# Attention-times-value product in the chunked scan: wider first pass over two PSUM banks, a merged three-bank PSUM tensor, and the waits and vector adds around it

A Trainium2 kernel in raw Bass, reviewed for correctness before it was run.

## The reference

~~~python
import numpy as np
import jax
import jax.numpy as jnp
def _softmax(x, axis=-1):
    return jax.nn.softmax(x, axis=axis)
def _gelu(x):
    return jax.nn.gelu(x, approximate=True)
def _silu(x):
    return jax.nn.silu(x)
def _sigmoid(x):
    return jax.nn.sigmoid(x)
def _layernorm(x, axis=-1, eps=1e-05):
    m = jnp.mean(x, axis=axis, keepdims=True)
    v = jnp.var(x, axis=axis, keepdims=True)
    return (x - m) / jnp.sqrt(v + eps)
def _scatter_add(tgt, idx, src, axis=0):
    return tgt.at[idx].add(src)
def _segment_sum(src, seg, n):
    return jax.ops.segment_sum(src, seg, n)
kernel_name = 'mk_seq_preln_d1_jaxref_r4_c3c013'
def setup_inputs(seed: int=0):
    np.random.seed(seed)
    _w = jnp.asarray
    def _L0_attn_setup():
        import jax, jax.numpy as jnp
        import numpy as np
        B, T, C = (4, 512, 512)
        H = 32
        N = C // H
        N_LAYER = 12
        LAYER_ID = 6
        EPS = 1e-05 * 144
        key = jax.random.key(seed)
        ks = jax.random.split(key, 8)
        r01 = LAYER_ID / N_LAYER
        r1a0 = 1.0 - LAYER_ID / N_LAYER
        ddd = jnp.arange(C, dtype=jnp.float32) / C
        time_maa_k = (ddd ** r1a0).reshape(1, 1, C)
        time_maa_v = time_maa_k + 0.3 * r01
        time_maa_r = (ddd ** (0.5 * r1a0)).reshape(1, 1, C)
        time_maa_g = time_maa_r
        h = jnp.arange(H, dtype=jnp.float32) / (H - 1)
        time_decay = (-6.0 + 5.0 * h ** (0.7 + 0.3 * r01)).reshape(H, 1)
        zigzag = (((jnp.arange(H) + 1) % 3).astype(jnp.float32) - 1.0) * 0.1
        time_faaaa = (r01 * (1.0 - h) + zigzag).reshape(H, 1)
        def W(k):
            return jax.random.normal(k, (C, C), dtype=jnp.float32) * 0.02
        return {'x': jax.random.normal(ks[0], (B, T, C), dtype=jnp.float32), 'time_maa_k': time_maa_k, 'time_maa_v': time_maa_v, 'time_maa_r': time_maa_r, 'time_maa_g': time_maa_g, 'time_decay': time_decay, 'time_faaaa': time_faaaa, 'Wr': W(ks[1]), 'Wk': W(ks[2]), 'Wv': W(ks[3]), 'Wg': W(ks[4]), 'Wo': W(ks[5]), 'gamma': jnp.ones((C,), jnp.float32), 'beta': jnp.zeros((C,), jnp.float32)}
    _L0_attn_in = _L0_attn_setup()
    def _L0_ffn_setup():
        import jax, jax.numpy as jnp
        import numpy as np
        key = jax.random.key(seed)
        k1, k2, k3, k4, k5 = jax.random.split(key, 5)
        B, L, H, N = (2, 512, 512, 2048)
        x = jax.random.normal(k1, (B, L, H), dtype=jnp.float32)
        W0 = jax.random.normal(k2, (N, H), dtype=jnp.float32) * (1.0 / np.sqrt(H))
        bias0 = jax.random.normal(k3, (N,), dtype=jnp.float32) * 0.02
        W1 = jax.random.normal(k4, (H, N), dtype=jnp.float32) * (1.0 / np.sqrt(N))
        bias1 = jax.random.normal(k5, (H,), dtype=jnp.float32) * 0.02
        return {'x': x, 'W0': W0, 'bias0': bias0, 'W1': W1, 'bias1': bias1}
    _L0_ffn_in = _L0_ffn_setup()
    _d = {'L0_attn_x': _L0_attn_in['x'], 'L0_attn_time_maa_k': _L0_attn_in['time_maa_k'], 'L0_attn_time_maa_v': _L0_attn_in['time_maa_v'], 'L0_attn_time_maa_r': _L0_attn_in['time_maa_r'], 'L0_attn_time_maa_g': _L0_attn_in['time_maa_g'], 'L0_attn_time_decay': _L0_attn_in['time_decay'], 'L0_attn_time_faaaa': _L0_attn_in['time_faaaa'], 'L0_attn_Wr': _L0_attn_in['Wr'], 'L0_attn_Wk': _L0_attn_in['Wk'], 'L0_attn_Wv': _L0_attn_in['Wv'], 'L0_attn_Wg': _L0_attn_in['Wg'], 'L0_attn_Wo': _L0_attn_in['Wo'], 'L0_attn_gamma': _L0_attn_in['gamma'], 'L0_attn_beta': _L0_attn_in['beta'], 'L0_ffn_W0': _L0_ffn_in['W0'], 'L0_ffn_bias0': _L0_ffn_in['bias0'], 'L0_ffn_W1': _L0_ffn_in['W1'], 'L0_ffn_bias1': _L0_ffn_in['bias1']}
    _x0 = _d['L0_attn_x']
    _d['L0_attn_x'] = jax.random.normal(jax.random.fold_in(jax.random.key(seed), 1), (4, 2048, 512), dtype=_x0.dtype)
    del _x0
    return _d
def reference(L0_attn_x, L0_attn_time_maa_k, L0_attn_time_maa_v, L0_attn_time_maa_r, L0_attn_time_maa_g, L0_attn_time_decay, L0_attn_time_faaaa, L0_attn_Wr, L0_attn_Wk, L0_attn_Wv, L0_attn_Wg, L0_attn_Wo, L0_attn_gamma, L0_attn_beta, L0_ffn_W0, L0_ffn_bias0, L0_ffn_W1, L0_ffn_bias1):
    def _L0_attn_ref(x, time_maa_k, time_maa_v, time_maa_r, time_maa_g, time_decay, time_faaaa, Wr, Wk, Wv, Wg, Wo, gamma, beta):
        import jax, jax.numpy as jnp
        import numpy as np
        B, T, C = (4, 512, 512)
        H = 32
        N = C // H
        N_LAYER = 12
        LAYER_ID = 6
        EPS = 1e-05 * 144
        B, T, C = x.shape
        Hh = time_decay.shape[0]
        Nn = C // Hh
        Q = 64 if T % 64 == 0 else 128 if T % 128 == 0 else T
        nC = T // Q
        xx = jnp.pad(x, ((0, 0), (1, 0), (0, 0)))[:, :T] - x
        xk = x + xx * time_maa_k
        xv = x + xx * time_maa_v
        xr = x + xx * time_maa_r
        xg = x + xx * time_maa_g
        r = (xr @ Wr.T).reshape(B, T, Hh, Nn).transpose(0, 2, 1, 3)
        k = (xk @ Wk.T).reshape(B, T, Hh, Nn).transpose(0, 2, 3, 1)
        v = (xv @ Wv.T).reshape(B, T, Hh, Nn).transpose(0, 2, 1, 3)
        g = jax.nn.silu(xg @ Wg.T)
        w = jnp.exp(-jnp.exp(time_decay))
        u = time_faaaa
        ws = (w ** Q).reshape(1, Hh, 1, 1)
        qa = jnp.arange(Q)
        wk = (w ** (Q - 1 - qa)[None, :]).reshape(1, Hh, 1, Q)
        wb = (w ** qa[None, :]).reshape(1, Hh, Q, 1)
        i = qa[:, None]
        j = qa[None, :]
        pw = w.reshape(Hh, 1, 1) ** jnp.maximum(i - j - 1, 0)[None]
        w_mat = jnp.where(i > j, pw, jnp.where(i == j, u.reshape(Hh, 1, 1), jnp.zeros((), x.dtype))).reshape(1, Hh, Q, Q)
        rr = r.reshape(B, Hh, nC, Q, Nn).transpose(2, 0, 1, 3, 4)
        kk = k.reshape(B, Hh, Nn, nC, Q).transpose(3, 0, 1, 2, 4)
        vv = v.reshape(B, Hh, nC, Q, Nn).transpose(2, 0, 1, 3, 4)
        def step(state, inp):
            rc, kc, vc = inp
            att = rc @ kc * w_mat
            yc = att @ vc + rc @ state * wb
            new_state = ws * state + kc * wk @ vc
            return (new_state, yc)
        state0 = jnp.zeros((B, Hh, Nn, Nn), x.dtype)
        _, ys = jax.lax.scan(step, state0, (rr, kk, vv))
        y = ys.transpose(1, 0, 3, 2, 4).reshape(B, T, Hh, Nn)
        mu = jnp.mean(y, axis=-1, keepdims=True)
        var = jnp.mean(jnp.square(y - mu), axis=-1, keepdims=True)
        yn = ((y - mu) / jnp.sqrt(var + EPS)).reshape(B, T, C) * gamma + beta
        out = yn * g @ Wo.T
        return out
    def _L0_ffn_ref(x, W0, bias0, W1, bias1):
        import jax, jax.numpy as jnp
        import numpy as np
        B, L, H = x.shape
        X = x.reshape(-1, H).astype(jnp.float16)
        D = jnp.dot(X.astype(jnp.float32), W0.T) + bias0
        D = jax.nn.gelu(D, approximate=False).astype(jnp.float16)
        E = jnp.dot(D.astype(jnp.float32), W1.T) + bias1
        return E.astype(jnp.float16).reshape(B, L, H)
    x = L0_attn_x
    x = x + _L0_attn_ref(_layernorm(x, axis=-1), L0_attn_time_maa_k, L0_attn_time_maa_v, L0_attn_time_maa_r, L0_attn_time_maa_g, L0_attn_time_decay, L0_attn_time_faaaa, L0_attn_Wr, L0_attn_Wk, L0_attn_Wv, L0_attn_Wg, L0_attn_Wo, L0_attn_gamma, L0_attn_beta)
    x = x + _L0_ffn_ref(_layernorm(x, axis=-1), L0_ffn_W0, L0_ffn_bias0, L0_ffn_W1, L0_ffn_bias1)
    return x
_drawn_inputs = setup_inputs
def setup_inputs(seed=0):
    import zlib
    import numpy as np
    out = dict(_drawn_inputs(seed))
    spreads = {'L0_attn_gamma': (1.0, 0.6), 'L0_attn_beta': (0.0, 0.8)}
    factors = {'L0_attn_time_faaaa': 8.0, 'L0_ffn_bias0': 4.946, 'L0_ffn_bias1': 3.532}
    for name, (base, spread) in spreads.items():
        noise = np.random.default_rng([zlib.crc32(name.encode()), seed]).standard_normal(out[name].shape)
        drawn = base * np.exp(spread * noise) if base else spread * noise
        out[name] = jnp.asarray(drawn.astype(out[name].dtype))
    for name, factor in factors.items():
        out[name] = (out[name] * factor).astype(out[name].dtype)
    return out
~~~

## The kernel before

This version passed the check below.

Parts that the change does not touch are left out, as marked.

~~~python
from contextlib import ExitStack
import numpy as np
import concourse.bass as bass
from concourse import mybir
F32, F16, I32 = mybir.dt.float32, mybir.dt.float16, mybir.dt.int32
ALU = mybir.AluOpType
ACT = mybir.ActivationFunctionType
AX = mybir.AxisListType
P = 128
C = 512
H, N = 32, 16
G = C // P
HID = 2048
Q = 64
BT, NT = 256, 2
NCH = BT // Q
T = 2048
NH = HID // P
UNITS = 16
RING = 5
LN_EPS = 1e-5
GN_EPS = 1e-5 * 144
KS = 2.0 ** 10
ATT_S = 2.0 ** -5
STATE_S = 2.0 ** -7
YG_S = 2.0 ** -1
EXP_BITS = 0x7F800000
RSQRT_MAGIC = 0x5F3759DF
def due(count):
    return not isinstance(count, int) or count > 0
RSQRT_STEPS = 11
# ... lines 32 to 45 left out
PASSES = ((0, 0), (0, 1), (1, 0))
STACK_PER = 16 * 3
K_, R_, V_, G_, O_ = range(5)
ORDER = (K_, R_, V_, G_, O_)
PIECES = 8
PREPARED_AT = (("R1", "V0", "V1", "G0", "sc1", "G1", "sc2", "sc3"),
               ("V0", "V1", "X1", "G0", "sc1", "G1", "sc2", "sc3"))
SQRT_BIAS = 0x1FC00000
POW2_PER = 7
def piece(n, place):
    return PIECES * n + PREPARED_AT[n].index(place) if n < 2 and place in PREPARED_AT[n] else None
def rows(t):
    return slice(P * t, P * t + P)
def by_head(ap):
    return ap.rearrange("p (h d) -> p h d", h=H)
def program(nc, ctx, a, consts, x, out, wd, nb):
    def sb(name, shape, dt=F32, own=ctx):
        return own.enter_context(nc.sbuf_tensor(name, shape, dt))
    def ps(name, shape, dt=F32):
        return ctx.enter_context(nc.psum_tensor(name, shape, dt))
    def sem(name):
        return ctx.enter_context(nc.semaphore(name))
# ... lines 68 to 74 left out
    WT = sb("WT", [P, 5, 2, G, C], F16)
# ... lines 76 to 79 left out
    f_most = sb("f_most", [P, 1])
    ring = sb("ring", [P, RING, 2, 2 * C], F16)
    hT = sb("hT", [P, NH, BT], F16)
    x1 = sb("x1", [P, 2, NT, C])
    maa = sb("maa", [P, 4, G])
# ... lines 85 to 92 left out
    bet = sb("bet", [P, G])
    gn_eps = sb("gn_eps", [P, 1])
    half_rho_g = sb("half_rho_g", [P, 1])
    out_scale = sb("out_scale", [P, 1])
    b0 = sb("b0", [P, NH])
    b1 = sb("b1", [P, C])
    xa = sb("xa", [P, NT, C])
    bn = sb("bn", [P, NT, 6])
    mv = sb("mv", [P, NT, 2])
    ln_a, ln_r, ln_t, ln_n = (sb(f"ln_{c}", [P, NT]) for c in "artn")
    xnT = sb("xnT", [P, G, BT + 1])
    dx = sb("dx", [P, G, BT])
    mixf = sb("mixf", [P, 2, G, BT])
    mix = sb("mix", [P, 2, 2, G, BT], F16)
    B = ps("B", [P, C])
    T16 = ps("T", [P, 2 * C], F16)
    T32 = T16[:, :].bitcast(F32)
    s_ident, s_const, s_maa, s_tin, s_b = (sem(f"s_{v}") for v in ("ident", "const", "maa", "tin", "b"))
    s_xa, s_st, s_kx, s_rx = (sem(f"s_{v}") for v in ("xa", "st", "kx", "rx"))
    s_raw = [sem(f"s_raw{t}") for t in range(PIECES)]
    s_stash = [sem(f"s_stash{t}") for t in range(PIECES)]
    s_psq, s_pm, s_pall, s_pscl, s_ptr, s_phi, s_plo = (
        sem(f"s_{v}") for v in ("psq", "pm", "pall", "pscl", "ptr", "phi", "plo"))
    s_xr = [sem(f"s_xr{t}") for t in range(2)]
    s_vbd = [sem(f"s_vbd{t}") for t in range(NT)]
    s_w = [sem(f"s_w{t}") for t in range(RING)]
    s_e0, s_n, s_x, s_t = (sem(f"s_{v}") for v in ("e0", "n", "x", "t"))
    s_bn, s_ln, s_xn, s_X, s_xT, s_carry, s_dx, s_mix, s_mh, s_ml = (
        sem(f"s_{v}") for v in ("bn", "ln", "xn", "X", "xT", "carry", "dx", "mix", "mh", "ml"))
    s_pK, s_pR, s_pG, s_pV, s_kh, s_kl, s_rh, s_rl = (
        sem(f"s_{v}") for v in ("pK", "pR", "pG", "pV", "kh", "kl", "rh", "rl"))
    s_vh, s_vl, s_vw, s_vwh, s_vwl, s_kN, s_tg, s_gT = (
        sem(f"s_{v}") for v in ("vh", "vl", "vw", "vwh", "vwl", "kN", "tg", "gT"))
    s_sc, s_am, s_ah, s_al, s_av, s_in, s_kv, s_km, s_S, s_wsf, s_Sh, s_Sl, s_yi, s_y = (
        sem(f"s_{v}") for v in ("sc", "am", "ah", "al", "av", "in", "kv", "km", "S", "wsf", "Sh", "Sl", "yi", "y"))
    s_sq, s_gs, s_gn, s_yn, s_yT, s_af, s_yg, s_ygh, s_ygl, s_Wo, s_x1, s_zero = (
        sem(f"s_{v}") for v in ("sq", "gs", "gn", "yn", "yT", "af", "yg", "ygh", "ygl", "Wo", "x1", "zero"))
    s_fbn, s_fln, s_xh, s_fx, s_up, s_h, s_dn, s_e, s_o = (
        sem(f"s_{v}") for v in ("fbn", "fln", "xh", "fx", "up", "h", "dn", "e", "o"))
    LN_STEPS = 2 * NT + 2 + RSQRT_STEPS
    LN_PER, GN_PER = 2 + RSQRT_STEPS, 1 + RSQRT_STEPS
    def dve_ln(eng, n, k):
        if k < NT:
            if k == 0:
                eng.wait_ge(s_xa, 16 * (n + 1))
            eng.bn_stats(bn[:, k, :], xa[:, k, :]).then_inc(s_bn, 1)
        elif k < 2 * NT:
            t = k - NT
            eng.wait_ge(s_bn, 2 * NT * n + t + 1)
            eng.bn_aggr(mv[:, t, :], bn[:, t, :]).then_inc(s_bn, 1)
        elif k == 2 * NT:
            eng.wait_ge(s_bn, 2 * NT * (n + 1))
            eng.tensor_scalar(ln_a[:, :], mv[:, :, 1], LN_EPS, None, ALU.add).then_inc(s_ln, 1)
        elif k <= 2 * NT + RSQRT_STEPS:
            at = LN_PER * n + 1
# ... lines 148 to 219 left out
    def dve_power(eng, k, done, at, most, root, scale):
# ... lines 221 to 226 left out
        elif k == 2:
            op = eng.tensor_scalar(root.bitcast(I32), root.bitcast(I32), 1.0, float(SQRT_BIAS), ALU.mult, ALU.add)
        elif k == 3:
            op = eng.tensor_scalar(root.bitcast(I32), root.bitcast(I32), EXP_BITS, None, ALU.bitwise_and)
# ... lines 231 to 237 left out
    def prepare():
        own = ctx.enter_context(ExitStack())
        raw = sb("raw", [P, 5, G, C], F32, own)
        centring = sb("centring", [P, P], F32, own)
        junk = sb("junk", [P, G * C], F32, own)
        sums = sb("sums", [P, 5], F32, own)
        scl = sb("scl", [P, 5], F32, own)
        tabs = sb("tabs", [P, 3 * Q + 2 + 8], F32, own)
        dist, after, same = (tabs[:, Q * k:Q * k + Q] for k in range(3))
        ages = tabs[:, 3 * Q:3 * Q + 2]
        mine = tabs[:, 3 * Q + 2:3 * Q + 10]
        ep = sb("ep", [P, NT * 8], F32, own)
        up = sb("up", [P, NT * 8], F32, own)
        un = sb("un", [P, H], F32, own)
        en = sb("en", [P, H], F32, own)
        en_mine = sb("en_mine", [P, G, 8], F32, own)
        ec = sb("ec", [P, G], F32, own)
        diag = sb("diag", [P, NT * 8, Q], F32, own)
        tp = own.enter_context(nc.psum_tensor("tp", [P, 3, 2, C], F32))
        landed = [own.enter_context(nc.semaphore(f"landed{u}")) for u in range(5)]
        s_tab, s_sum, s_all, s_tr, s_hi, s_lo = (
            own.enter_context(nc.semaphore(f"s_{v}")) for v in ("tab", "sum", "all", "tr", "hi", "lo"))
        s_scl = [own.enter_context(nc.semaphore(f"s_scl{u}")) for u in range(5)]
        nq = NT * 8
        def full(u):
            return 16 * G if u in (K_, R_) else 16
        def load(eng, u):
            if u in (K_, R_):
                source = weights[u].rearrange("(b q e) c -> b e q c", b=G, q=4)
                for b in range(G):
                    eng.dma_start(raw[:, u, b, :], source[b]).then_inc(landed[u], 16)
            else:
                eng.dma_start(raw[:, u, :, :], weights[u].rearrange("(b p) c -> p b c", p=P)).then_inc(landed[u], 16)
        def act_square(eng, u):
# ... lines 272 to 274 left out
            eng.activation(junk[:, :], raw[:, u, :, :].rearrange("p b c -> p (b c)"), ACT.Square,
                           accum_out=sums[:, u:u + 1]).then_inc(s_sum, 1)
        def pool_most(eng, u):
            eng.wait_ge(s_sum, ORDER.index(u) + 1)
            eng.partition_all_reduce(sums[:, u:u + 1], sums[:, u:u + 1], P,
                                     bass.bass_isa.ReduceOp.max).then_inc(s_all, 1)
        def dve_scale(eng, u):
            eng.wait_ge(s_all, ORDER.index(u) + 1)
            for k in range(POW2_PER - 1):
                dve_power(eng, k, s_scl[u], 0, sums[:, u:u + 1], rho[:, u:u + 1], scl[:, u:u + 1])
            eng.wait_ge(s_scl[u], POW2_PER - 1)
        def act_hi(eng, u):
            eng.wait_ge(s_scl[u], POW2_PER - 1)
            for half in range(2):
                at = 2 * ORDER.index(u) + half
                eng.wait_ge(s_tr, at + 1)
                eng.activation(WT[:, u, 0, 2 * half:2 * half + 2, :], tp[:, at % 3, :, :], ACT.Identity,
                               scale=scl[:, u:u + 1]).then_inc(s_hi, 1)
        def dve_lo(eng, u):
            for half in range(2):
                at = 2 * ORDER.index(u) + half
                two = slice(2 * half, 2 * half + 2)
                eng.wait_ge(s_hi, at + 1)
                eng.scalar_tensor_tensor(out=WT[:, u, 1, two, :], in0=tp[:, at % 3, :, :], scalar=scl[:, u:u + 1],
                                         in1=WT[:, u, 0, two, :], op0=ALU.mult, op1=ALU.subtract).then_inc(s_lo, 1)
        def act_exps(eng):
            eng.wait_ge(s_n, 8)
            for q in range(nq):
                eng.activation(wmask[:, q, :], dist, ACT.Exp, scale=ep[:, q:q + 1]).then_inc(s_x, 1)
            eng.activation(wb[:, :], wb[:, :], ACT.Exp).then_inc(s_x, 1)
            eng.activation(wk[:, :], wk[:, :], ACT.Exp).then_inc(s_x, 1)
            eng.activation(ws[:, :], ec[:, :], ACT.Exp, scale=-float(Q)).then_inc(s_x, 1)
        def dve_exponents(eng):
            eng.wait_ge(s_tab, 48)
            eng.wait_ge(s_e0, 1)
            eng.tensor_scalar(wb[:, :], en[:, :], ages[:, 0:1], None, ALU.mult).then_inc(s_n, 1)
            eng.tensor_scalar(wk[:, :], en[:, :], ages[:, 1:2], None, ALU.mult).then_inc(s_n, 1)
            for p in range(2):
                half = slice(Q * p, Q * p + Q)
# ... lines 314 to 317 left out
            eng.wait_ge(s_n, 7)
            eng.tensor_reduce(ec[:, :], en_mine[:, :, :], AX.X, ALU.add).then_inc(s_n, 1)
            eng.tensor_tensor(diag[:, :, :], same.unsqueeze(1).to_broadcast([P, nq, Q]),
                              up[:, :].unsqueeze(2).to_broadcast([P, nq, Q]), ALU.mult).then_inc(s_n, 1)
        def dve_tables(eng):
# ... lines 323 to 326 left out
            eng.wait_ge(s_n, 9)
            eng.tensor_tensor(wmask[:, :, :], wmask[:, :, :], diag[:, :, :], ALU.add).then_inc(s_t, 1)
            eng.tensor_scalar(wb[:, :], wb[:, :], ATT_S / STATE_S, None, ALU.mult).then_inc(s_t, 1)
            eng.tensor_scalar(wk[:, :], wk[:, :], STATE_S / KS, None, ALU.mult).then_inc(s_t, 1)
# ... lines 331 to 350 left out
        with nc.Block() as block:
            @block.sync
            def _(eng):
                eng.dma_start(xa[:, :, :], x_rows(x, 0)).then_inc(s_xa, 16)
                eng.dma_start(ident[:, :], consts["ident"]).then_inc(s_ident, 16)
                load(eng, K_)
                for m, v in enumerate(maas):
                    eng.dma_start(maa[:, m, :], v.rearrange("a b (g p) -> p (a b g)", p=P),
                                  allow_slow_non_contiguous=True).then_inc(s_maa, 16)
                load(eng, R_)
                eng.dma_start(centring[:, :], consts["centring"]).then_inc(s_const, 16)
# ... lines 362 to 367 left out
                eng.dma_start(b0[:, :], a["L0_ffn_bias0"].rearrange("(g p) -> p g", p=P),
                              allow_slow_non_contiguous=True).then_inc(s_b, 16)
                eng.dma_start(b1[:, :], a["L0_ffn_bias1"].partition_broadcast(P)).then_inc(s_b, 16)
            @block.tensor
            def _(eng):
                eng.wait_ge(s_ident, 16)
                for t in range(NT):
                    pe_X(eng, 0, t)
                for u in ORDER:
                    eng.wait_ge(landed[u], full(u))
                    if u == V_:
                        eng.wait_ge(s_const, 16)
                    for half in range(2):
                        at = 2 * ORDER.index(u) + half
                        if at >= 3:
                            eng.wait_ge(s_lo, at - 2)
                        for i in range(2):
                            for b in range(G):
                                dst = tp[:, at % 3, i, rows(b)]
                                src = raw[:, u, b, rows(2 * half + i)]
                                if u == V_:
                                    tr = eng.matmul(dst, src, centring[:, :], start=True, stop=True)
                                else:
                                    tr = eng.transpose(dst, src, ident[:, :])
                        tr.then_inc(s_tr, 1)
            @block.scalar
            def _(eng):
                eng.dma_start(en[:, :], decay.rearrange("h o -> (h o)").partition_broadcast(P)).then_inc(s_tab, 16)
                eng.dma_start(tabs[:, :], consts["tabs"]).then_inc(s_tab, 16)
                eng.dma_start(un[:, :], bonus.rearrange("h o -> (h o)").partition_broadcast(P)).then_inc(s_tab, 16)
                eng.dma_start(gam[:, :], gamma.rearrange("(g p) -> p g", p=P),
                              allow_slow_non_contiguous=True).then_inc(s_tin, 16)
                eng.dma_start(bet[:, :], beta.rearrange("(g p) -> p g", p=P),
                              allow_slow_non_contiguous=True).then_inc(s_tin, 16)
                eng.dma_start(headmask[:, :], consts["headmask"]).then_inc(s_tin, 16)
                eng.wait_ge(s_tab, 48)
# ... lines 404 to 424 left out
            def _(eng):
# ... lines 426 to 439 left out
                dve_tables(eng)
        own.close()
    prepare()
    kT = sb("kT", [P, 2, G, BT], F16)
    rT = sb("rT", [P, 2, G, BT], F16)
    kx = sb("kx", [P, 4, G, BT], F16)
    rx = sb("rx", [P, 4, G, BT], F16)
    vbd = sb("vbd", [P, NT, 2, 2, 2, C // 2], F16)
    kN = sb("kN", [P, 2, G, NT, P], F16)
    vN = sb("vN", [P, NT, 2, 2, C // 2], F16)
    vw32 = sb("vw32", [P, C])
    vw = sb("vw", [P, NT, 2, C], F16)
    gT = sb("gT", [P, G, BT])
    att32 = sb("att32", [P, 2, C])
    att = sb("att", [P, 2, 2, 2 * C], F16)
    kv = sb("kv", [P, C])
    S = sb("S", [P, C])
    Shl = sb("Shl", [P, 2, 2, C], F16)
    yi = sb("yi", [P, C])
    ysq = yi
    y = sb("y", [P, NT, C])
    gn_s, gn_a, gn_r, gn_t = (sb(f"gn_{c}", [P, NT, H]) for c in "sart")
    ygT = sb("ygT", [P, G, BT])
    yg = sb("yg", [P, 2, G, BT], F16)
    f_bn = sb("f_bn", [P, NT, 6])
    f_mv = sb("f_mv", [P, NT, 2])
    fl_a, fl_r, fl_t, fl_n = (sb(f"fl_{c}", [P, NT]) for c in "artn")
    xh = sb("xh", [P, NT, C], F16)
    xT = sb("xT", [P, NT, G, P], F16)
    e16 = sb("e16", [P, NT, C], F16)
    sc = ps("sc", [P, 2, C])
    Y = ps("Y", [P, 2, C])
    F = ps("F", [P, 2, C])
    def in_step(n):
        return n < nb, 1 <= n <= nb, 2 <= n <= nb + 1, n + 1 < nb, 3 <= n <= nb + 2
    def act_piece_square(eng, n, j):
        q = PIECES * n + j
        eng.wait_ge(s_raw[j], 16 * (n + 1))
        if due(q):
            eng.wait_ge(s_psq, q)
        eng.activation(xh[:, :, :].rearrange("p t c -> p (t c)"), raw_piece(j), ACT.Square,
                       accum_out=f_sum[:, q:q + 1]).then_inc(s_psq, 1)
    def pool_piece_most(eng, k):
        if k == 0:
            eng.wait_ge(s_psq, PIECES)
            most = f_sum[:, 0:PIECES]
        else:
# ... lines 487 to 518 left out
    def act_prepare(eng, n, place):
# ... lines 520 to 525 left out
        eng.wait_ge(s_psq, PIECES * n + q % PIECES + 1)
        eng.activation(parts_of(q % PIECES)[:, :, 0:C], F[:, :, :], ACT.Identity, scale=scale).then_inc(s_phi, 1)
    def dve_prepare(eng, n, place):
        q = piece(n, place)
# ... lines 530 to 541 left out
    def pe_project_T(eng, out, w, n, m, half):
        for gg in range(2):
            g = 2 * half + gg
            for i, (a, b) in enumerate(PASSES):
                for kk in range(G):
                    mm = eng.matmul(out[:, gg * BT:(gg + 1) * BT], WT[:, w, a, kk, rows(g)],
                                    mix[:, m % 2, b, kk, :], start=(i == 0 and kk == 0), stop=(i == 2 and kk == G - 1))
        return mm
    def pe_mixed(eng, n, m):
        eng.wait_ge(s_ml, 4 * n + m + 1)
        eng.wait_ge(s_mh, 4 * n + m + 1)
    def pe_K(eng, n, half):
        if due(n):
            eng.wait_ge(s_am, 8 * (n - 1) + 7 + half)
        pe_project_T(eng, sc[:, half, :], K_, n, 0, half).then_inc(s_pK, 1)
    def pe_R(eng, n, half):
        if half == 0:
            if due(n - 1):
                eng.wait_ge(s_x1, NT * (n - 1))
            pe_project_T(eng, B, R_, n, 1, 0).then_inc(s_pR, 1)
        else:
            if due(NCH * n):
                eng.wait_ge(s_km, NCH * n)
            pe_project_T(eng, T32, R_, n, 1, 1).then_inc(s_pR, 1)
    def pe_V(eng, n, t):
        if due(NT * n):
            eng.wait_ge(s_yi if t else s_y, NT * n)
        for i, (a, b) in enumerate(PASSES):
            for kk in range(G):
                mm = eng.matmul(Y[:, t, :], mix[:, 0, a, kk, rows(t)], WT[:, V_, b, kk, :],
                                start=(i == 0 and kk == 0), stop=(i == 2 and kk == G - 1))
        mm.then_inc(s_pV, 1)
    def pe_yT(eng, n):
        p = n - 1
        if n < nb:
            eng.wait_ge(s_kl, 2 * n + 2)
        else:
            eng.wait_ge(s_am, 8 * nb)
        for t in range(NT):
            eng.wait_ge(s_yn, NT * p + t + 1)
            for g in range(G):
                tr = eng.transpose(sc[:, t, rows(g)], y[:, t, rows(g)], ident[:, :])
            tr.then_inc(s_yT, 1)
    def pe_scores(eng, n, c):
# ... lines 586 to 590 left out
        for x in range(2):
            if c:
                eng.wait_ge(s_am, 8 * n + 2 * (c - 1) + x + 1)
            for gg in range(2):
                g = 2 * x + gg
                for q in range(4):
                    for p in range(2):
                        head = slice(Q * p, Q * p + Q)
                        mm = eng.matmul(sc[Q * p:Q * p + Q, x, gg * BT + Q * q:gg * BT + Q * q + Q],
                                        kx[head, q, g, Q * c:Q * c + Q], rx[head, q, g, Q * c:Q * c + Q],
                                        start=True, stop=True)
            mm.then_inc(s_sc, 1)
    def pe_att_v(eng, n, t):
        if t:
            eng.wait_ge(s_y, NT * n + 1)
        else:
            eng.wait_ge(s_vl, NT * n + 1)
        eng.wait_ge(s_vbd[t], 64 * (n + 1))
        eng.wait_ge(s_al, 8 * n + 4 * t + 4)
        for q in range(16):
            for i, (a, b) in enumerate(PASSES):
                for cc in range(2):
                    mm = eng.matmul(Y[Q * cc:Q * cc + Q, 0, 2 * N * q:2 * N * (q + 1)],
                                    att[:, cc, a, Q * q:Q * q + Q], vbd[:, t, cc, b, :, N * q:N * q + N],
                                    start=(i == 0), stop=(i == 2))
                    if q == 15 and i == 2:
                        mm.then_inc(s_av, 1)
    def pe_from_state(eng, n, t):
        eng.wait_ge(s_km, NCH * n + 2 * t + 2)
        if n == 0 and t == 0:
            eng.wait_ge(s_zero, 2)
        if due(NCH * n + 2 * t + 1):
            eng.wait_ge(s_Sl, NCH * n + 2 * t + 1)
        for g in range(G):
            for i, (a, b) in enumerate(PASSES):
                for cc in range(2):
                    at = P * t + Q * cc
                    mm = eng.matmul(Y[Q * cc:Q * cc + Q, 1, rows(g)], rT[:, a, g, at:at + Q],
                                    Shl[:, cc, b, rows(g)], start=(i == 0), stop=(i == 2))
                    if g == G - 1 and i == 2:
                        mm.then_inc(s_in, 1)
    def pe_kv(eng, n, t, ahead):
        if t == 0:
            if ahead:
                eng.wait_ge(s_xT, NT * (n + 2))
            else:
                eng.wait_ge(s_rl, 2 * n + 2)
            eng.wait_ge(s_vl, NT * n + 2)
        else:
            eng.wait_ge(s_km, NCH * n + 1)
            eng.wait_ge(s_yi, NT * n + 1)
        eng.wait_ge(s_vwl, NT * n + t + 1)
        eng.wait_ge(s_vwh, NT * n + t + 1)
        eng.wait_ge(s_kN, 16 * (n + 1))
        for g in range(G):
            for i, (a, b) in enumerate(PASSES):
                for cc in range(2):
                    part = slice(Q * cc, Q * cc + Q)
                    dst = Y[:, 1, rows(g)] if cc else T32[:, rows(g)]
                    mm = eng.matmul(dst, kN[part, a, g, t, :], vw[part, t, b, rows(g)],
                                    start=(i == 0), stop=(i == 2))
                    if g == G - 1 and i == 2:
                        mm.then_inc(s_kv, 1)
    def pe_G(eng, n, half, ahead):
        if half == 0:
            pe_mixed(eng, n, 3)
# ... lines 657 to 662 left out
    def pe_Wo(eng, n, t):
# ... lines 664 to 671 left out
        eng.wait_ge(s_ygl, NT * p + t + 1)
        for i, (a, b) in enumerate(PASSES):
            for kk in range(G):
                mm = eng.matmul(B[:, :], yg[:, a, kk, rows(t)], WT[:, O_, b, kk, :],
                                start=(i == 0 and kk == 0), stop=(i == 2 and kk == G - 1))
        mm.then_inc(s_Wo, 1)
    def pe_up(eng, n, j):
        f = n - 2
# ... lines 680 to 689 left out
        for i in range(2):
            for a in range(2):
                for kk in range(G):
                    mm = eng.matmul(F[:, j % 2, i * BT:(i + 1) * BT],
                                    ring[:, use % RING, i, a * C + kk * P:a * C + (kk + 1) * P], xT[:, :, kk, :],
                                    start=(kk == 0 and a == 0), stop=(kk == G - 1 and a == 1))
        mm.then_inc(s_up, 1)
    def pe_down(eng, f, j):
        use = UNITS * f + 8 + j
# ... lines 699 to 701 left out
        for i in range(2):
            k = 2 * j + i
            for t in range(NT):
                for a in range(2):
                    mm = eng.matmul(F[:, t, :], hT[:, k, rows(t)], ring[:, use % RING, i, a * C:(a + 1) * C],
                                    start=(k == 0 and a == 0), stop=(k == NH - 1 and a == 1))
        mm.then_inc(s_dn, 1)
    def pe_next_X(eng, n):
        eng.wait_ge(s_rl, 2 * n + 1)
# ... lines 711 to 713 left out
    def pe_step(eng, n):
# ... lines 715 to 799 left out
        if ff:
            pe_down(eng, n - 2, 3)
    def dve_lo(eng, projected, dst, half):
        g2 = slice(2 * half, 2 * half + 2)
        return eng.scalar_tensor_tensor(out=dst[:, 1, g2, :], in0=projected.rearrange("p (g t) -> p g t", g=2),
# ... lines 805 to 808 left out
    def dve_R_lo(eng, n, half):
        eng.wait_ge(s_rh, 2 * n + half + 1)
        dve_lo(eng, T32 if half else B[:, :], rT, half).then_inc(s_rl, 1)
    def dve_variance(eng, n, t):
        eng.wait_ge(s_sq, NT * n + t + 1)
        eng.tensor_reduce(gn_s[:, t, :], by_head(ysq[:, :]), AX.X, ALU.add).then_inc(s_gs, 1)
    def dve_normalize(eng, n, k):
        if k == 0:
            dve_variance(eng, n, 1)
        elif k == 1:
            eng.wait_ge(s_gs, NT * n + NT)
            eng.tensor_scalar(gn_a[:, :, :], gn_s[:, :, :], 1.0 / N, gn_eps[:, 0:1], ALU.mult, ALU.add).then_inc(s_gn, 1)
        elif k < 2 + RSQRT_STEPS:
            at = GN_PER * n + 1
# ... lines 823 to 831 left out
    def dve_gated(eng, n):
        eng.wait_ge(s_af, G * (n + 1))
        for t in range(NT):
            eng.tensor_tensor(ygT[:, :, rows(t)], ygT[:, :, rows(t)], gT[:, :, rows(t)], ALU.mult).then_inc(s_yg, 1)
    def dve_residual(eng, n, t):
        eng.wait_ge(s_xr[n % 2], 16 * (n // 2 + 1))
        eng.wait_ge(s_Wo, NT * n + t + 1)
        eng.scalar_tensor_tensor(out=x1[:, n % 2, t, :], in0=B[:, :], scalar=out_scale[:, 0:1],
                                 in1=x1[:, n % 2, t, :], op0=ALU.mult, op1=ALU.add).then_inc(s_x1, 1)
    def dve_carry(eng, n):
        eng.wait_ge(s_mix, 4 * n)
# ... lines 843 to 869 left out
    def dve_state(eng, n, c):
        eng.wait_ge(s_kv, NCH * n + c + 1)
        dst = kv[:, :].rearrange("p (g c) -> p g c", g=G)
        src = (Y[:, 1, :] if c % 2 else T32).rearrange("p (g c) -> p g c", g=G)
        mask = headmask[:, :].unsqueeze(1).to_broadcast([P, G, P])
        if c < NCH - 1:
            eng.tensor_tensor(dst, src, mask, ALU.mult).then_inc(s_km, 1)
        else:
            eng.scalar_tensor_tensor(out=dst, in0=src, scalar=flag[:, n + 1:n + 2], in1=mask,
                                     op0=ALU.mult, op1=ALU.mult).then_inc(s_km, 1)
        eng.wait_ge(s_km, NCH * n + c + 1)
        fading = ws
        if c == NCH - 1:
            eng.wait_ge(s_wsf, n + 1)
            fading = wsf
        if due(NCH * n + c):
            eng.wait_ge(s_Sl, NCH * n + c)
        else:
            eng.wait_ge(s_zero, 1)
        for g in range(G):
            last = eng.scalar_tensor_tensor(out=S[:, rows(g)], in0=S[:, rows(g)], scalar=fading[:, g:g + 1],
                                            in1=kv[:, rows(g)], op0=ALU.mult, op1=ALU.add)
        last.then_inc(s_S, 1)
    def dve_gate(eng, n, half):
        eng.wait_ge(s_tg, 2 * n + half + 1)
        g2 = slice(2 * half, 2 * half + 2)
        eng.scalar_tensor_tensor(out=gT[:, g2, :], in0=gT[:, g2, :], scalar=1.0,
                                 in1=B[:, :].rearrange("p (g t) -> p g t", g=2),
                                 op0=ALU.add, op1=ALU.mult).then_inc(s_gT, 1)
    def dve_take_y(eng, n, t):
        eng.wait_ge(s_in, NCH * n + 2 * t + 2)
        eng.wait_ge(s_av, NCH * n + 2 * t + 2)
        if due(NT * n + t):
            eng.wait_ge(s_gs, NT * n + t)
        eng.tensor_tensor(by_head(yi[:, :]), by_head(Y[:, 1, :]), wb[:, :].unsqueeze(2).to_broadcast([P, H, N]),
                          ALU.mult).then_inc(s_yi, 1)
        eng.wait_ge(s_yi, NT * n + t + 1)
        if due(NT * n):
            eng.wait_ge(s_yT, NT * n)
        eng.tensor_tensor(y[:, t, :], Y[:, 0, :], yi[:, :], ALU.add).then_inc(s_y, 1)
    def dve_fln(eng, f):
        eng.wait_ge(s_x1, NT * (f + 1))
        for t in range(NT):
            eng.bn_stats(f_bn[:, t, :], x1[:, f % 2, t, :]).then_inc(s_fbn, 1)
        for t in range(NT):
            eng.wait_ge(s_fbn, 2 * NT * f + t + 1)
            eng.bn_aggr(f_mv[:, t, :], f_bn[:, t, :]).then_inc(s_fbn, 1)
        eng.wait_ge(s_fbn, 2 * NT * (f + 1))
        eng.tensor_scalar(fl_a[:, :], f_mv[:, :, 1], LN_EPS, None, ALU.add).then_inc(s_fln, 1)
        at = LN_PER * f + 1
        eng.wait_ge(s_fln, at)
        for k in range(RSQRT_STEPS):
            rsqrt_step(eng, k, s_fln, at, fl_a[:, :], fl_r[:, :], fl_t[:, :])
        eng.wait_ge(s_fln, at + RSQRT_STEPS)
        eng.scalar_tensor_tensor(out=fl_n[:, :], in0=f_mv[:, :, 0], scalar=-1.0, in1=fl_r[:, :],
                                 op0=ALU.mult, op1=ALU.mult).then_inc(s_fln, 1)
    def dve_e(eng, f):
        eng.wait_ge(s_dn, 8 * (f + 1))
        for t in range(NT):
            if due(NT * (f - 1) + t + 1):
                eng.wait_ge(s_o, NT * (f - 1) + t + 1)
            eng.scalar_tensor_tensor(out=e16[:, t, :], in0=F[:, t, :], scalar=f_rho[:, PIECES:PIECES + 1], in1=b1[:, :],
                                     op0=ALU.mult, op1=ALU.add).then_inc(s_e, 1)
    def dve_step(eng, n):
        att_n, tail, ff, ahead, late = in_step(n)
        if not att_n:
            dve_e(eng, n - 3)
        for k in range(LN_STEPS):
            if ahead:
                dve_ln(eng, n + 1, k)
            if att_n:
# ... lines 941 to 944 left out
                if 7 <= k < 11:
                    dve_mix(eng, n, 3, k - 7)
            if tail and k < 2 + RSQRT_STEPS + NT:
                dve_normalize(eng, n - 1, k)
        if att_n:
# ... lines 950 to 1022 left out
        if att_n:
            dve_take_y(eng, n, 1)
    def act_project_hi(eng, projected, at, dst, half, src, made):
        eng.wait_ge(projected, at)
        eng.activation(dst[:, 0, 2 * half:2 * half + 2, :], src.rearrange("p (g t) -> p g t", g=2), ACT.Copy,
# ... lines 1028 to 1033 left out
    def act_R_hi(eng, n, half):
        if due(n) and half == 0:
            eng.wait_ge(s_rx, STACK_PER * n)
            eng.wait_ge(s_in, NCH * n)
        act_project_hi(eng, s_pR, 2 * n + half + 1, rT, half, T32 if half else B[:, :], s_rh)
    def act_V_hi(eng, n, t):
# ... lines 1040 to 1044 left out
    def act_vw_hi(eng, n, t):
        if due(NCH * n):
            eng.wait_ge(s_kv, NCH * n)
        eng.wait_ge(s_vw, NT * n + t + 1)
        eng.activation(vw[:, t, 0, :], vw32[:, :], ACT.Copy).then_inc(s_vwh, 1)
    def act_gated(eng, n):
# ... lines 1051 to 1053 left out
        for g in range(G):
            eng.activation(ygT[:, g, :].rearrange("p (t i) -> p t i", t=NT), sc[:, :, rows(g)],
                           ACT.Identity, bias=bet[:, g:g + 1], scale=gam[:, g:g + 1]).then_inc(s_af, 1)
    def act_gated_hi(eng, n):
        if due(NT * n):
            eng.wait_ge(s_Wo, NT * n)
        for t in range(NT):
            eng.wait_ge(s_yg, NT * n + t + 1)
            eng.activation(yg[:, 0, :, rows(t)], ygT[:, :, rows(t)], ACT.Copy).then_inc(s_ygh, 1)
    def act_weights_hi(eng, n, c):
        if due(NCH * n + c - 1):
            eng.wait_ge(s_av, NCH * n + c - 1)
        for x in range(2):
            eng.wait_ge(s_am, 8 * n + 2 * c + x + 1)
            eng.activation(att[:, c % 2, 0, C * x:C * x + C], att32[:, x, :], ACT.Copy).then_inc(s_ah, 1)
    def act_state_hi(eng, n, c):
        eng.wait_ge(s_S, NCH * n + c + 1)
        if due(NCH * n + c):
            eng.wait_ge(s_in, NCH * n + c)
        eng.activation(Shl[:, (c + 1) % 2, 0, :], S[:, :], ACT.Copy).then_inc(s_Sh, 1)
    def act_gate(eng, n, half):
# ... lines 1075 to 1079 left out
    def act_square(eng, n, t):
        eng.wait_ge(s_y, NT * n + t + 1)
        eng.activation(ysq[:, :], y[:, t, :], ACT.Square).then_inc(s_sq, 1)
    def act_fnorm(eng, f):
# ... lines 1084 to 1209 left out
    def pool_state_lo(eng, n, c):
        eng.wait_ge(s_Sh, NCH * n + c + 1)
        b = (c + 1) % 2
        eng.tensor_tensor(Shl[:, b, 1, :], S[:, :], Shl[:, b, 0, :], ALU.subtract).then_inc(s_Sl, 1)
    def pool_o(eng, f):
        for t in range(NT):
            eng.wait_ge(s_e, NT * f + t + 1)
            eng.tensor_tensor(x1[:, f % 2, t, :], e16[:, t, :], x1[:, f % 2, t, :], ALU.add).then_inc(s_o, 1)
    def pool_step(eng, n):
        att_n, tail, ff, ahead, late = in_step(n)
# ... lines 1220 to 1234 left out
    def sp_weights(eng, use):
# ... lines 1236 to 1244 left out
        eng.dma_start(ring[:, use % RING, :, :], wd[use % UNITS].rearrange("p (k e) -> p k e", k=2)).then_inc(
            s_w[use % RING], 16)
    def sp_stack(eng, dst, src, which, landed):
        for i in range(3):
            eng.dma_start(dst[i:P:4, :, :, :], src[:, PASSES[i][which], :, :]).then_inc(landed, 16)
    def sp_kx(eng, n):
        if due(8 * n):
# ... lines 1252 to 1254 left out
    def sp_k_tokens(eng, n):
        if due(NCH * n):
            eng.wait_ge(s_kv, NCH * n)
        eng.wait_ge(s_kl, 2 * n + 2)
        eng.dma_start_transpose(kN[:, :, :, :, :].rearrange("p a g t c -> p (a g t) c"),
# ... lines 1260 to 1269 left out
    def sp_vbd(eng, n, t):
        eng.wait_ge(s_vl, NT * n + t + 1)
        if due(NCH * (n - 1) + 2 * t + 2):
            eng.wait_ge(s_av, NCH * (n - 1) + 2 * t + 2)
        for c in range(2):
            for p in range(2):
                eng.dma_start(vbd[Q * p:Q * p + Q, t, c, :, p, :], vN[Q * c:Q * c + Q, t, :, p, :]).then_inc(s_vbd[t], 16)
    def sp_step(eng, n):
        att_n, tail, ff, ahead, late = in_step(n)
# ... lines 1279 to 1343 left out
    with nc.Block() as block:
# ... lines 1345 to 1363 left out
        def _(eng):
            eng.memset(S[:, :], 0.0).then_inc(s_zero, 1)
            eng.memset(Shl[:, 0, :, :].rearrange("p a c -> p (a c)").bitcast(F32), 0.0).then_inc(s_zero, 1)
            for t in (kx, rx):
                eng.memset(t[:, :, :, :].rearrange("p q g t -> p (q g t)").bitcast(F32), 0.0)
            eng.memset(vbd[:, :, :, :, :, :].rearrange("p t c a b d -> p (t c a b d)").bitcast(F32), 0.0).then_inc(s_zero, 1)
            for n in steps:
                pool_step(eng, n)
# ... lines 1372 to 1376 left out
_INS = ['L0_attn_x', 'L0_attn_time_maa_k', 'L0_attn_time_maa_v', 'L0_attn_time_maa_r', 'L0_attn_time_maa_g',
# ... lines 1378 to 1392 left out
def kernel(**inputs):
# ... lines 1394 to 1397 left out
    for name in _INS:
        v = np.ascontiguousarray(inputs[name])
        arrays[f"in_{name}"] = v
        aps[name] = nc.dram_tensor(f"in_{name}", v.shape, mybir.dt.from_np(v.dtype), kind="ExternalInput").ap()
    for name, v in constants().items():
        v = np.ascontiguousarray(v)
        arrays[f"const_{name}"] = v
        consts[name] = nc.dram_tensor(f"const_{name}", v.shape, mybir.dt.from_np(v.dtype), kind="ExternalInput").ap()
    shape = inputs["L0_attn_x"].shape
    wd = nc.dram_tensor("w_dram", (UNITS, P, 4 * C), F16, kind="Internal").ap()
    out = nc.dram_tensor("out", shape, F32, kind="ExternalOutput").ap()
# ... lines 1409 to 1412 left out
~~~

## The change

The product of attention weights and values used three narrow matmuls per head pair and chunk, one for each hi/lo pass. The new version streams the hi and lo values together against the hi weights in one 64-column matmul, then adds the lo-weight pass onto the first 32 columns. That cuts the matmul count by a third, but the result now needs two banks, so the old `T32` bank joins `Y` in one tensor `YT` and serves as the second. The vector engine sums the two column halves with the state term, and the waits on `T32` move to the new last reader.

~~~diff
--- before.py
+++ after.py
@@ -104,10 +104,11 @@
     dx = sb("dx", [P, G, BT])
     mixf = sb("mixf", [P, 2, G, BT])
     mix = sb("mix", [P, 2, 2, G, BT], F16)
     B = ps("B", [P, C])
-    T16 = ps("T", [P, 2 * C], F16)
-    T32 = T16[:, :].bitcast(F32)
+    YT = ps("YT", [P, 3, C])
+    Y = YT[:, 0:2, :]
+    T32 = YT[:, 2, :]
     s_ident, s_const, s_maa, s_tin, s_b = (sem(f"s_{v}") for v in ("ident", "const", "maa", "tin", "b"))
     s_xa, s_st, s_kx, s_rx = (sem(f"s_{v}") for v in ("xa", "st", "kx", "rx"))
     s_raw = [sem(f"s_raw{t}") for t in range(PIECES)]
     s_stash = [sem(f"s_stash{t}") for t in range(PIECES)]
@@ -124,8 +125,9 @@
     s_vh, s_vl, s_vw, s_vwh, s_vwl, s_kN, s_tg, s_gT = (
         sem(f"s_{v}") for v in ("vh", "vl", "vw", "vwh", "vwl", "kN", "tg", "gT"))
     s_sc, s_am, s_ah, s_al, s_av, s_in, s_kv, s_km, s_S, s_wsf, s_Sh, s_Sl, s_yi, s_y = (
         sem(f"s_{v}") for v in ("sc", "am", "ah", "al", "av", "in", "kv", "km", "S", "wsf", "Sh", "Sl", "yi", "y"))
+    s_ylo = sem("s_ylo")
     s_sq, s_gs, s_gn, s_yn, s_yT, s_af, s_yg, s_ygh, s_ygl, s_Wo, s_x1, s_zero = (
         sem(f"s_{v}") for v in ("sq", "gs", "gn", "yn", "yT", "af", "yg", "ygh", "ygl", "Wo", "x1", "zero"))
     s_fbn, s_fln, s_xh, s_fx, s_up, s_h, s_dn, s_e, s_o = (
         sem(f"s_{v}") for v in ("fbn", "fln", "xh", "fx", "up", "h", "dn", "e", "o"))
@@ -252,9 +254,10 @@
         en = sb("en", [P, H], F32, own)
         en_mine = sb("en_mine", [P, G, 8], F32, own)
         ec = sb("ec", [P, G], F32, own)
         diag = sb("diag", [P, NT * 8, Q], F32, own)
-        tp = own.enter_context(nc.psum_tensor("tp", [P, 3, 2, C], F32))
+        tp4 = own.enter_context(nc.psum_tensor("tp4", [P, 2, 2, C], F32))
+        tp = (tp4[:, 0, :, :], tp4[:, 1, :, :], Y)
         landed = [own.enter_context(nc.semaphore(f"landed{u}")) for u in range(5)]
         s_tab, s_sum, s_all, s_tr, s_hi, s_lo = (
             own.enter_context(nc.semaphore(f"s_{v}")) for v in ("tab", "sum", "all", "tr", "hi", "lo"))
         s_scl = [own.enter_context(nc.semaphore(f"s_scl{u}")) for u in range(5)]
@@ -287,16 +290,16 @@
             eng.wait_ge(s_scl[u], POW2_PER - 1)
             for half in range(2):
                 at = 2 * ORDER.index(u) + half
                 eng.wait_ge(s_tr, at + 1)
-                eng.activation(WT[:, u, 0, 2 * half:2 * half + 2, :], tp[:, at % 3, :, :], ACT.Identity,
+                eng.activation(WT[:, u, 0, 2 * half:2 * half + 2, :], tp[at % 3], ACT.Identity,
                                scale=scl[:, u:u + 1]).then_inc(s_hi, 1)
         def dve_lo(eng, u):
             for half in range(2):
                 at = 2 * ORDER.index(u) + half
                 two = slice(2 * half, 2 * half + 2)
                 eng.wait_ge(s_hi, at + 1)
-                eng.scalar_tensor_tensor(out=WT[:, u, 1, two, :], in0=tp[:, at % 3, :, :], scalar=scl[:, u:u + 1],
+                eng.scalar_tensor_tensor(out=WT[:, u, 1, two, :], in0=tp[at % 3], scalar=scl[:, u:u + 1],
                                          in1=WT[:, u, 0, two, :], op0=ALU.mult, op1=ALU.subtract).then_inc(s_lo, 1)
         def act_exps(eng):
             eng.wait_ge(s_n, 8)
             for q in range(nq):
@@ -382,9 +385,9 @@
                         if at >= 3:
                             eng.wait_ge(s_lo, at - 2)
                         for i in range(2):
                             for b in range(G):
-                                dst = tp[:, at % 3, i, rows(b)]
+                                dst = tp[at % 3][:, i, rows(b)]
                                 src = raw[:, u, b, rows(2 * half + i)]
                                 if u == V_:
                                     tr = eng.matmul(dst, src, centring[:, :], start=True, stop=True)
                                 else:
@@ -467,9 +470,8 @@
     xh = sb("xh", [P, NT, C], F16)
     xT = sb("xT", [P, NT, G, P], F16)
     e16 = sb("e16", [P, NT, C], F16)
     sc = ps("sc", [P, 2, C])
-    Y = ps("Y", [P, 2, C])
     F = ps("F", [P, 2, C])
     def in_step(n):
         return n < nb, 1 <= n <= nb, 2 <= n <= nb + 1, n + 1 < nb, 3 <= n <= nb + 2
     def act_piece_square(eng, n, j):
@@ -559,10 +561,10 @@
             if due(n - 1):
                 eng.wait_ge(s_x1, NT * (n - 1))
             pe_project_T(eng, B, R_, n, 1, 0).then_inc(s_pR, 1)
         else:
-            if due(NCH * n):
-                eng.wait_ge(s_km, NCH * n)
+            if due(NT * n):
+                eng.wait_ge(s_y, NT * n)
             pe_project_T(eng, T32, R_, n, 1, 1).then_inc(s_pR, 1)
     def pe_V(eng, n, t):
         if due(NT * n):
             eng.wait_ge(s_yi if t else s_y, NT * n)
@@ -604,17 +606,23 @@
         if t:
             eng.wait_ge(s_y, NT * n + 1)
         else:
             eng.wait_ge(s_vl, NT * n + 1)
+        eng.wait_ge(s_km, NCH * n + 2 * t + 1)
         eng.wait_ge(s_vbd[t], 64 * (n + 1))
         eng.wait_ge(s_al, 8 * n + 4 * t + 4)
         for q in range(16):
-            for i, (a, b) in enumerate(PASSES):
+            at = 4 * N * (q % 8)
+            for a in range(2):
                 for cc in range(2):
-                    mm = eng.matmul(Y[Q * cc:Q * cc + Q, 0, 2 * N * q:2 * N * (q + 1)],
-                                    att[:, cc, a, Q * q:Q * q + Q], vbd[:, t, cc, b, :, N * q:N * q + N],
-                                    start=(i == 0), stop=(i == 2))
-                    if q == 15 and i == 2:
+                    pair = YT[Q * cc:Q * cc + Q, 2 * (q // 8), at:at + 4 * N]
+                    if a == 0:
+                        mm = eng.matmul(pair, att[:, cc, 0, Q * q:Q * q + Q], vbd[:, t, cc, :, :, N * q:N * q + N],
+                                        start=True, stop=False)
+                    else:
+                        mm = eng.matmul(pair[:, 0:2 * N], att[:, cc, 1, Q * q:Q * q + Q],
+                                        vbd[:, t, cc, 0, :, N * q:N * q + N], start=False, stop=True)
+                    if q == 15 and a == 1:
                         mm.then_inc(s_av, 1)
     def pe_from_state(eng, n, t):
         eng.wait_ge(s_km, NCH * n + 2 * t + 2)
         if n == 0 and t == 0:
@@ -637,9 +645,9 @@
                 eng.wait_ge(s_rl, 2 * n + 2)
             eng.wait_ge(s_vl, NT * n + 2)
         else:
             eng.wait_ge(s_km, NCH * n + 1)
-            eng.wait_ge(s_yi, NT * n + 1)
+            eng.wait_ge(s_y, NT * n + 1)
         eng.wait_ge(s_vwl, NT * n + t + 1)
         eng.wait_ge(s_vwh, NT * n + t + 1)
         eng.wait_ge(s_kN, 16 * (n + 1))
         for g in range(G):
@@ -905,9 +913,14 @@
                           ALU.mult).then_inc(s_yi, 1)
         eng.wait_ge(s_yi, NT * n + t + 1)
         if due(NT * n):
             eng.wait_ge(s_yT, NT * n)
-        eng.tensor_tensor(y[:, t, :], Y[:, 0, :], yi[:, :], ALU.add).then_inc(s_y, 1)
+        halves = YT[:, 0:3:2, :].rearrange("p k (q b d) -> p k q b d", q=8, b=2)
+        dst = y[:, t, :].rearrange("p (k q d) -> p k q d", k=2, q=8)
+        sums = yi[:, :].rearrange("p (k q d) -> p k q d", k=2, q=8)
+        eng.tensor_tensor(sums, halves[:, :, :, 1, :], sums, ALU.add).then_inc(s_ylo, 1)
+        eng.wait_ge(s_ylo, NT * n + t + 1)
+        eng.tensor_tensor(dst, halves[:, :, :, 0, :], sums, ALU.add).then_inc(s_y, 1)
     def dve_fln(eng, f):
         eng.wait_ge(s_x1, NT * (f + 1))
         for t in range(NT):
             eng.bn_stats(f_bn[:, t, :], x1[:, f % 2, t, :]).then_inc(s_fbn, 1)
~~~

## The check

The check is the build for the chip, then a run in the instruction-level simulator with its race detector on. The run must end, and the outputs must be finite and agree with the reference within bounds. The ways it can end:

A. it passes
B. a data race: two accesses to the same memory (SBUF, PSUM or DRAM) that nothing orders, a PSUM bank conflict among them
C. a semaphore race: a wait that different increments can meet, or an increment or clear that is not ordered with a wait and can change what the wait sees
D. deadlock or hang: instructions wait on each other for ever, whether the build finds the cycle, the simulator stops, or the run times out
E. NaN or inf turns up in an output or on the way
F. wrong values: finite, but they differ from the reference by more than the check allows
G. a read of memory that was never written or still holds another tile's data, or an access out of bounds
H. the build refuses the kernel: no space, an operand or instruction that the hardware rules do not allow, or a check of the builder such as low-precision accumulation
I. the chip stops the program with an error

## The review, before the run

**Bank budget.** In `prepare`, `B` (1), `YT` (3) and `tp4` (4) make 8 banks. Afterwards `B`, `YT`, `sc` (2) and `F` (2) make 8. `tp[2]` is `Y`, banks 0-1 of `YT`. The `T32` bank, which the early `pe_X` presumably uses, is not in it. Reuse of `tp` still has `eng.wait_ge(s_lo, at - 2)`. The old `tp` space was also reused after that block, so the crossing into the main block is no weaker.

**Who owns `T32` (YT bank 2) over one step:**
- `pe_R(n,1)` writes it. Its wait is now `s_y >= NT*n`, the end of `dve_take_y(n-1,1)`. That also implies the dropped `s_km >= NCH*n`: `take_y` waits `s_in`, and `pe_from_state(n-1,1)` waits `s_km >= 4(n-1)+4`.
- `pe_kv(n,0)` writes it after `s_xT` or `s_rl`, as before.
- `pe_att_v(n,0)` writes it after `s_km >= 4n+1`, when chunk 0 has been read.
- `dve_take_y(n,0)` reads it after `s_av >= 4n+2`.
- `pe_kv(n,1)` writes chunk 2 after `s_y >= 2n+1`. The old `s_yi` would have been too early, and it was changed.
- `pe_att_v(n,1)` waits `s_km >= 4n+3`, when chunk 2 has been read.

Every handover is covered.

**Banks 0 and 1.** `pe_V(n,0)` and `pe_att_v(n,1)` wait for `s_y`, which now follows both vector adds. Once the result of `pe_V` has been taken, bank 1 is read only by the `yi` multiply and `dve_state`, so `s_yi` remains right for `pe_V(n,1)`. The stepped read `YT[:, 0:3:2, :]` skips bank 1. The next bank 1 writer within a step, `pe_kv(n,1)`, waits for `s_y` anyway.

**Accumulation.** The Trainium skill's PSUM page says a starting matmul clears written-bits over its bank and the quadrants it writes, while data stays. The two `cc` halves are partitions 0-63 and 64-127, so they share no quadrant. Within a half the order is start on 64 columns, add on the first 32, then the next `q`. No open sum is cleared. Columns 32-63 never receive a matmul with `stop=True`. Per the same page that flag has no effect on the hardware; a checker tracking groups by exact column range could object.

**Indices.** `at` is 64*(q%8), at most 448+64=512, so each output stays in one bank. The moving operand is [128,2,2,16], 64 elements, ordered hi then lo. In `halves`, `b=0` holds hi·hi+lo·hi and `b=1` holds hi·lo, exactly the three `PASSES`. Output column 256k+32q+d equals the old 32·(8k+q)+d.

**Vector adds.** Each takes one PSUM input and one SBUF input, with three free dimensions. The in-place add on `yi` follows `s_yi`, and the second add follows `s_ylo`, incremented once per call and awaited at `NT*n+t+1`. `act_square` overwrites `yi` only after `s_y`. The next write of `yi` waits `s_gs`.

**Counts.** `s_av` still rises twice per `t`, at `q == 15 and a == 1` for each `cc`, so waits in units of `NCH` hold.

**Deadlock.** The new `s_km` wait needs `pe_kv(t)` before `pe_att_v(t)` on PE, and `pe_step` is not shown. The old waits point that way: `pe_kv(n,1)` asked for `s_yi` and `pe_att_v(n,1)` for the later `s_y`. The state chain also favours issuing kv first. On the vector engine, `dve_state(n,0)` must precede the chunk-3 masking, since chunk-2 weights need `s_av >= 4n+1`; the serial state chain makes that likely. The `s_y` wait in `pe_kv(n,1)` pulls in `s_yT >= NT*n`, met by `pe_yT` before the scores.

**Names.** `Y` is now an access pattern rather than a handle, and its visible uses only slice it or pass it whole as an operand, through `tp`. `T16` is gone, so a hidden use would break the build.

**Least trust:** the unseen PE and vector order around the new `s_km` wait in `pe_att_v`, then the unstopped columns.

A 79%, B 5%, C 1%, D 6%, E 1%, F 2%, G 2%, H 3%, I 1%.

Forecast: A.

## The result

The version passed the check. It also gave the right result on a Trainium2 chip.

## An earlier try

An earlier version of this change was refused by the build:

~~~text
AssertionError: ran out of PSUM while allocating tensor tp (dt.float32[128, 3, 2, 512])
  line 1421, in kernel: build(nc, aps, consts, wd, out)
  line 1388, in build: program(nc, ctx, a, consts, tiles(a["L0_attn_x"]), tiles(out), wd, ntok // BT)
  line 444, in program: prepare()
  line 258, in prepare: tp = own.enter_context(nc.psum_tensor("tp", [P, 3, 2, C], F32))
~~~

From that version to this one:

~~~diff
--- before.py
+++ after.py
@@ -249,19 +249,20 @@
         ages = tabs[:, 3 * Q:3 * Q + 2]
         mine = tabs[:, 3 * Q + 2:3 * Q + 10]
         ep = sb("ep", [P, NT * 8], F32, own)
         up = sb("up", [P, NT * 8], F32, own)
         un = sb("un", [P, H], F32, own)
         en = sb("en", [P, H], F32, own)
         en_mine = sb("en_mine", [P, G, 8], F32, own)
         ec = sb("ec", [P, G], F32, own)
         diag = sb("diag", [P, NT * 8, Q], F32, own)
-        tp = own.enter_context(nc.psum_tensor("tp", [P, 3, 2, C], F32))
+        tp4 = own.enter_context(nc.psum_tensor("tp4", [P, 2, 2, C], F32))
+        tp = (tp4[:, 0, :, :], tp4[:, 1, :, :], Y)
         landed = [own.enter_context(nc.semaphore(f"landed{u}")) for u in range(5)]
         s_tab, s_sum, s_all, s_tr, s_hi, s_lo = (
             own.enter_context(nc.semaphore(f"s_{v}")) for v in ("tab", "sum", "all", "tr", "hi", "lo"))
         s_scl = [own.enter_context(nc.semaphore(f"s_scl{u}")) for u in range(5)]
         nq = NT * 8
         def full(u):
             return 16 * G if u in (K_, R_) else 16
         def load(eng, u):
             if u in (K_, R_):
@@ -284,26 +285,26 @@
             eng.wait_ge(s_all, ORDER.index(u) + 1)
             for k in range(POW2_PER - 1):
                 dve_power(eng, k, s_scl[u], 0, sums[:, u:u + 1], rho[:, u:u + 1], scl[:, u:u + 1])
             eng.wait_ge(s_scl[u], POW2_PER - 1)
         def act_hi(eng, u):
             eng.wait_ge(s_scl[u], POW2_PER - 1)
             for half in range(2):
                 at = 2 * ORDER.index(u) + half
                 eng.wait_ge(s_tr, at + 1)
-                eng.activation(WT[:, u, 0, 2 * half:2 * half + 2, :], tp[:, at % 3, :, :], ACT.Identity,
+                eng.activation(WT[:, u, 0, 2 * half:2 * half + 2, :], tp[at % 3], ACT.Identity,
                                scale=scl[:, u:u + 1]).then_inc(s_hi, 1)
         def dve_lo(eng, u):
             for half in range(2):
                 at = 2 * ORDER.index(u) + half
                 two = slice(2 * half, 2 * half + 2)
                 eng.wait_ge(s_hi, at + 1)
-                eng.scalar_tensor_tensor(out=WT[:, u, 1, two, :], in0=tp[:, at % 3, :, :], scalar=scl[:, u:u + 1],
+                eng.scalar_tensor_tensor(out=WT[:, u, 1, two, :], in0=tp[at % 3], scalar=scl[:, u:u + 1],
                                          in1=WT[:, u, 0, two, :], op0=ALU.mult, op1=ALU.subtract).then_inc(s_lo, 1)
         def act_exps(eng):
             eng.wait_ge(s_n, 8)
             for q in range(nq):
                 eng.activation(wmask[:, q, :], dist, ACT.Exp, scale=ep[:, q:q + 1]).then_inc(s_x, 1)
             eng.activation(wb[:, :], wb[:, :], ACT.Exp).then_inc(s_x, 1)
             eng.activation(wk[:, :], wk[:, :], ACT.Exp).then_inc(s_x, 1)
             eng.activation(ws[:, :], ec[:, :], ACT.Exp, scale=-float(Q)).then_inc(s_x, 1)
         def dve_exponents(eng):
@@ -379,19 +380,19 @@
                     eng.wait_ge(landed[u], full(u))
                     if u == V_:
                         eng.wait_ge(s_const, 16)
                     for half in range(2):
                         at = 2 * ORDER.index(u) + half
                         if at >= 3:
                             eng.wait_ge(s_lo, at - 2)
                         for i in range(2):
                             for b in range(G):
-                                dst = tp[:, at % 3, i, rows(b)]
+                                dst = tp[at % 3][:, i, rows(b)]
                                 src = raw[:, u, b, rows(2 * half + i)]
                                 if u == V_:
                                     tr = eng.matmul(dst, src, centring[:, :], start=True, stop=True)
                                 else:
                                     tr = eng.transpose(dst, src, ident[:, :])
                         tr.then_inc(s_tr, 1)
             @block.scalar
             def _(eng):
                 eng.dma_start(en[:, :], decay.rearrange("h o -> (h o)").partition_broadcast(P)).then_inc(s_tab, 16)
~~~

## Which parts matter

Each of these was run through the same check:

- the change without its part at lines 256 to 291 (from `tp = own.enter_context(nc.psum_tensor("tp", [P, 3, 2, C], F32))`) of the kernel before: was refused by the build ("AssertionError: ran out of PSUM while allocating tensor tp (dt.float32[128, 3, 2, 512]) /   line 1421, in kernel: build(nc, aps, consts, wd, out) /   line 1388, in build: program(nc, ctx, a, consts, tiles(a["L0_attn_x"]), tiles(out), wd, ntok // BT)")
- the change without its part at lines 608 to 616 (from `eng.wait_ge(s_vbd[t], 64 * (n + 1))`) of the kernel before: gave wrong values ("output 0 (4, 2048, 512): relative error 1.322e-01 (under 2e-2 is asked for); farthest at (1, 1326, 143): -1.9906127452850342 for -0.8647052645683289")
- the change without its part at lines 641 to 909 (from `eng.wait_ge(s_yi, NT * n + 1)`) of the kernel before: gave wrong values ("output 0 (4, 2048, 512): relative error 1.244e-01 (under 2e-2 is asked for); farthest at (2, 20, 302): 0.8846380710601807 for -0.3856271505355835")

## Why

**Bank budget.** The PSUM page gives 8 banks of 512 fp32 per partition.

- In `prepare`, `B` takes 1, `YT` takes 3 and `tp4` takes 4, which makes 8. With the old six-bank `tp` the sum is 10.
- The earlier try, and the run without that part, were both refused with "ran out of PSUM while allocating tensor tp". `tp = (tp4[:, 0, :, :], tp4[:, 1, :, :], Y)` therefore decides whether it builds.
- Inside the block, `Y` as the third buffer keeps the same reuse wait, `eng.wait_ge(s_lo, at - 2)`.

**Bank 2 of `YT` over a step.** In the printed code it now serves at least three jobs: half of R, the kv products of even chunks, and half of the attention product.

- `pe_att_v` writes it only after `eng.wait_ge(s_km, NCH * n + 2 * t + 1)`. That is 4n+1 or 4n+3, so `dve_state` has read chunk 0 or 2. A threshold one lower would be met before that read. Where an earlier wait on PE does not already cover it, kv data could be overwritten (not run).
- `pe_kv(n, 1)` writes it after `eng.wait_ge(s_y, NT * n + 1)`. The old `s_yi` rises after the multiply on bank 1, before either read of `halves`. Keeping it beside the new adds could let PE write bank 2 during those reads (not run).
- `pe_R` half 1 waits `s_y >= NT * n`, when the second add of the previous step has ended. The old `s_km` does not show that bank 2 has been read by the adds (not run).

**The sums.** The `a == 0` matmul starts 64 columns, hi·hi then hi·lo. The `a == 1` matmul adds lo·hi onto the first 32.

- The Trainium skill's PSUM page says a starting matmul clears written-bits over its whole bank in the quadrants it writes.
- The two `cc` halves lie in partitions 0-63 and 64-127. Within a half, both passes of one `q` finish before the next start, so no open sum loses its bits.
- Running all `a == 0` passes first and all `a == 1` passes afterwards would clear bits of earlier pairs, and their lo pass would overwrite (not run).
- Each output ends at column 64·7+64=512 at most, so it stays in one bank.

**Producer and consumer agree on layout.**

- Without the part at lines 608 to 616, the old loop fills bank 0 with finished 32-column sums while the reader expects hi and lo pairs in banks 0 and 2. That run gave relative error 1.322e-01.
- Without the part at lines 641 to 909, the new pairs meet the old add, which takes all of bank 0 as final and never reads bank 2. That run gave 1.244e-01.
- Both halves of the change are needed together.

**Vector adds.** Each has one PSUM input, `halves`, and one SBUF input, `sums`. The in-place add follows `s_yi`, and the second follows `s_ylo`, one increment per call against `NT * n + t + 1`.

**Not settled.** The two wrong-value runs each mix a wait with a layout, and the refused one tests no wait, so none tests a single wait. The PE and vector step orders are largely left out above. The pass shows there is no deadlock, but the printed code does not show whether the `s_km` wait is redundant behind another wait.

## On a chip

The version was also run on a Trainium2 chip and gave the right result, so little is left open for these inputs. By the PSUM page, two engines on one bank and quadrant at the same time raise an error and can damage data, and only the overlaps that occurred were exercised there. The same page says the stop flag has no observable effect, which covers the columns that never receive one.

## The review in hindsight

The forecast was right. The deciding step was the walk through "Who owns `T32` (YT bank 2) over one step", which names the writers and waits for R, kv and the attention product. It noted that "The old `s_yi` would have been too early, and it was changed". The index check, "Output column 256k+32q+d equals the old 32·(8k+q)+d", closed the layout question that two of the runs with a part left out turn on.

The bank count of 8 in `prepare` was also done with numbers, and the earlier refusal confirms it as a real limit.

The two doubts it left open were the hidden order around the new `s_km` wait and the columns without `stop=True`. The pass closed both. The first could not be settled from the printed code. For the second it already cited the page saying the flag has no effect on hardware, so only the simulator's view remained. The printed code shows no error in the reasoning, though "Every handover is covered" rests partly on lines left out.

## What to carry to other kernels

When a PSUM bank gains a new writer and reader, list every writer of it in step order and move each wait to the semaphore of the last read, not of an earlier read in the same helper. Add up banks in every allocation scope, setup code included: here four persistent banks beside a six-bank scratch tensor were refused. When the column layout of a product changes, derive the reader's view from the writer's index, since the runs with only one side changed gave finite wrong values. On trn2, finish every pass of one sum before the next start flag in that bank and quadrant.
